# A change to a kernel

A Trainium2 kernel in raw Bass. Each change is traced through the code before it is run; then its result is given, and at the end why.

## The inputs

From the reference program:

~~~python
kernel_name = 'mk_macaron_d1_jaxref_r8_0ca6c4'
~~~

The reference program's inputs, by name, type and shape:

~~~text
L0_attn_x: float32 [8, 512, 128]
L0_attn_Wq: float32 [128, 128]
L0_attn_bq: float32 [128]
L0_attn_Wk: float32 [128, 128]
L0_attn_bk: float32 [128]
L0_attn_Wv: float32 [128, 128]
L0_attn_bv: float32 [128]
L0_attn_gamma: float32 [128]
L0_attn_beta: float32 [128]
L0_ffn_ln_gamma: float32 [128]
L0_ffn_ln_beta: float32 [128]
L0_ffn_router_w: float32 [8, 128]
L0_ffn_gate_up_w: float32 [8, 768, 128]
L0_ffn_down_w: float32 [8, 128, 384]
L0_ffn_shared_gate_up_w: float32 [256, 128]
L0_ffn_shared_down_w: float32 [128, 128]
~~~

## The kernel

This version passes the check below. Parts that the changes do not touch are left out, as marked.

~~~python
import itertools
from collections import namedtuple
from contextlib import ExitStack
import concourse.bass as bass
from concourse import mybir
F32 = mybir.dt.float32
BF16 = mybir.dt.bfloat16
I32 = mybir.dt.int32
ALU = mybir.AluOpType
ACT = mybir.ActivationFunctionType
AX_X = mybir.AxisListType.X
P = 128
D = 128
NT = 32
TB = 4
STEPS = 8
GROUPS = ((3, 3, 2), (7, 1))
LISTS = ((2, 3, 6, 8), (3, 5, 6, 7, 8))
NG = sum(len(g) for g in GROUPS)
FIRST_CHAINS = (0, 1, 2, 3, 5, 8)
LATE = (3,)
EMPTY_AT = ()
RING, XRING = STEPS, 4
NE = 8
FF = 384
FC = FF // P
XW = D + 1
RESULTS = 2 * NT * P
YB = 12
EPS = 1e-5
SCALE = 128 ** -0.5
SLOPE = 0.01
TAKEN = -3.0e38
TAKEN_BELOW = -2.9e38
RSQRT_SEED = float(0x5F3759DF)
KTOP = 32
NSTEP = 3
def sums(counts):
    return tuple(itertools.accumulate(counts, initial=0))
SPARE = NE - 1
Phase = namedtuple("Phase", "layer group steps at lo hi blocks first last")
def phases():
    group = 0
    for layer in range(2):
        for lo, end in itertools.pairwise(sums(GROUPS[layer])):
            listed, at = 0, lo
            for to in (n for n in LISTS[layer] if lo < n <= end):
                last = to == end
                upto = 2 * TB * (to - lo) + (SPARE if last else -SPARE)
                yield Phase(layer, group, end - lo, at, lo, to, upto - listed, at == lo, last)
                listed, at = upto, to
            group += 1
PHASE = tuple(phases())
PHASES = len(PHASE)
FLUSHES = sums(p.last for p in PHASE)
FIRST = sums(p.blocks for p in PHASE)
STEPS_OF = tuple(p.steps for p in PHASE if p.last)
REGION = tuple(TB * n * P + P for n in STEPS_OF)
ROWS = tuple(NE * r + SPARE * P for r in REGION)
ROW0 = sums(ROWS)
GROUP_ROWS = -(-ROW0[-1] // NG)
MOST_B = max(p.blocks for p in PHASE)
Turn = namedtuple("Turn", "a A J p mixed searched routed")
def turns():
    searched = [[None] * EMPTY_AT.count(s) + [s] for s in range(STEPS)]
    a = [None, None, *itertools.chain(*searched), None, None]
    of = [(a[n], a[n - 1], a[n - 2], None if n + 1 == len(a) or a[n + 1] in LATE else a[n + 1]) for n in range(2, len(a))]
    for n, t in enumerate(of):
        yield Turn(*t, *(sum(u[k] is not None for u in of[:n + 1]) for k in (1, 0, 2)))
TURNS = tuple(turns())
ALONE = (0,) + LATE
LAST_G = STEPS_OF[-1]
RUNS = (0, FIRST[len(LISTS[0])], FIRST[-1])
WEAVE = {
    "sp": """
        8 3 2 14 2 2 8 5 35 z1 8 50 z1 7 26 z2 58 5 10 2 4 60 4 2 z1 6 z1 2 z1 3 z6""",
    "pe": """
        z4 1 2 1 1 z1 1 2 z4 1 3 3 z1 2 4 2 9 z1 1 4 2 4 z1 1 4 3 4 z1 2 4 2 4 z1 2 106 3 z1 3 z1 17 3 z1 3 3 3 4 12 3 z1 3 6 1 7 12 4 3 8 z1 21 3 z1 3 z1 3 4
        7 z2 1 z1 3 4 z1 4 z1 3 4 11 1 z1 1 z1 1 1 z5 3 1 3 z1 1 3 4 z1 3 z1 3 4 12 1 z1 1 z1 3 4 z1 4 z1 3 2 8 z2 2 z2 2 19 4 3 6 z1 23 4 3 2 z2""",
    "act": """
        z11 1 2 1 z4 2 2 z6 1 z4 1 5 3 3 z4 6 3 z4 1 4 3 z4 1 6 3 1 11 4 66 z3 3 2 z1 3 9 z3 3 3 z5 1 2 3 9 z3 3 3 z5 3 z4 1 5 10 z3 3 3 2 z4 1 z3 17 z3 3 3
        z1 2 z1 2 5 z8 3 z1 1 z1 2 z8 6 z1 3 8 z8 2 1 1 z1 1 z8 1 z2 1 z7 2 z1 2 z1 1 2 z8 5 z1 3 9 z8 3 z1 1 z1 2 z8 6 z1 3 7 z14 2 1 10 z3 4 3 3 z4 15 2 1
        z1 3 3 3 7 5 6""",
    "dve": """
        z51 1 z3 1 z1 1 z6 1 z14 1 z7 1 z2 1 z1 1 z68 2 z9 1 z7 1 z13 1 z9 1 z4 1 z1 1 z10 1 z14 1 z13 2 z4 1 z1 1 z10 1 z10 1 z4 1 z1 1 z5 1 z2 18 z3 1 z5 1
        z4 1 z7 1 z11 1 1 z1 1 z3 1 z2 1 z3 1 z9 1 z8 1 z11 1 z4 1 z4 1 z3 1 z3 1 z3 1 z7 1 z13 1 1 1 z4 1 z4 1 z7 1 z6 1 z3 1 z9 1 z17 1 z12 1 z3 1 1 z5 1
        z12 1 z3 1 z3 1 z1 1 z6 1 z5 1 z8 1 z13 1 z28 1 z3 1 z4 1 z5 1 z7 1 z7 1 1 z89 2 z9 1 z32 1 z3 1 z4 1 z4 1 z8 1 z3 1 z4 1 z13 1 z40 1 1 1 z5 1 z6 1
        z46 1 z17 1 z2 1 z4 1 z10 1 z2 1 1 z23 1 z1 1 z19 1 1 z2 1 z14 4 z25 1 z16 2 z5 2 z2 30 z7 2 z7 2 z7 3 z7 2 z7 1 z7 1 z8""",
    "pool": """
        z20 1 1 z2 1 z1 1 z2 2 2 z2 4 z1 2 z1 2 z1 3 2 z1 1 z1 2 z1 2 1 1 2 z1 2 2 2 2 z1 4 4 4 4 4 3 5 z1 2 4 4 4 2 2 z1 28 18 6 z1 4 z1 4 z1 2 2 z1 6 8 z1 2
        2 z2 2 1 z2 1 z8 6 4 z1 2 2 2 z2 2 2 z1 6 z1 2 2 1 z5 1 z2 1 5 z1 2 4 2 z1 8 z1 2 2 4 2 z1 1 5 z3 2 6 3 5 z1 4 4""",
}
VALUES, AFTER, AFTER_LATE, PICKS, SHARED, SHARED_LATE = 9, 13, 12, 19, 26, 31
def block_parts(ahead=True):
    for e in range(NE):
        yield e, 4
    for lo, hi in itertools.pairwise(RUNS):
        down = lo
        if ahead:
            yield lo, 0
        for B in range(lo, hi):
            if not ahead:
                yield B, 0
            elif B + 1 < hi:
                yield B + 1, 0
            yield B, 1
            if B > lo and B in FIRST:
                yield B - 1, 3
                down = B
            yield B, 2
            upto = B if B + 1 in FIRST else B - 1
            while down < upto:
                yield down, 3
                down += 1
        yield hi - 1, 3
class Weave:
    def __init__(self, name, kinds, make, ahead=True):
        counts = [[0] * int(w[1:]) if w[0] == "z" else [int(w)] for w in WEAVE[name].split()]
        self.counts = itertools.chain(*counts)
        self.parts = (p for p in block_parts(ahead) if p[1] in kinds)
        self.make = make
    def __call__(self):
        for _ in range(next(self.counts)):
            self.make(*next(self.parts))
    def rest(self):
        assert next(self.counts, None) is None
        for p in self.parts:
            self.make(*p)
def macaron(nc, x, wq, bq, wk, bk, wv, bv, ga, ba, gf, bf, rw, guw, dnw, sguw, sdnw, out, xs, yt):
    ctx = ExitStack()
    with ctx:
        def sb(name, shape, dt=F32):
            return ctx.enter_context(nc.sbuf_tensor(name, shape, dt))
        def sem(name):
            return ctx.enter_context(nc.semaphore(name))
        def bank(name):
            return ctx.enter_context(nc.psum_tensor(name, [P, TB, P], F32))
        ps_g = bank("ps_g0"), bank("ps_g1")
        ps_u, ps_h = bank("ps_u"), bank("ps_h")
        ps_x, ps_y = bank("ps_x"), bank("ps_y")
        w0, w1 = bank("w0"), bank("w1")
        weight_banks = ps_g[0], ps_u, ps_h, ps_x, ps_y, ps_g[1]
        ps_lg = w1[:, 0, 0:TB * NE].rearrange("p (t e) -> p t e", e=NE)
        ps_pf = w1[:, 1, 0:(TB + 1) * NE].rearrange("p (t e) -> p t e", e=NE)
        def ff(t):
            return t[:, 0:FC, :].rearrange("p c f -> p (c f)")
        ident = sb("ident", [P, P])
        upper = sb("upper", [P, P], BF16)
        ones = sb("ones", [P, P], BF16)
        one_f = sb("one_f", [P, P])
        first_w = sb("first_w", [P, NE])
        region0 = sb("region0", [P, NG, NE])
        blk_no = sb("blk_no", [P, MOST_B])
        blk_row = sb("blk_row", [P, MOST_B])
        result_no = sb("result_no", [P, NT, 2], I32)
        pads = sb("pads", [P, NE + SPARE, XW])
        ga_b, ba_b, bv_b = (sb(n, [P, D]) for n in ("ga_b", "ba_b", "bv_b"))
        bq_c, bk_c, gf_c, bf_c = (sb(n, [P, 1]) for n in ("bq_c", "bk_c", "gf_c", "bf_c"))
        raw_gu = sb("raw_gu", [P, NE, 2 * FC, D])
        raw_dn = sb("raw_dn", [P, NE, FF])
        raw_sm = sb("raw_sm", [P, 6, P])
        raw_rw = sb("raw_rw", [NE, D])
        gu_t = sb("gu_t", [P, NE, 2 * FF])
        dn_t = sb("dn_t", [P, NE, FF])
        sm_t = sb("sm_t", [P, 6, P])
        rw_t = sb("rw_t", [P, NE])
        sg_t, su_t, sd_t, wq_t, wk_t, wv_t = (sm_t[:, n, :] for n in range(6))
        xres = sb("xres", [P, NT, D])
        lg_all = sb("lg_all", [P, NT, NE])
        oh_all = sb("oh_all", [P, 2, NT, NE])
        m1_all = sb("m1_all", [P, NT])
        gates = sb("gates", [P, 2, NT])
        run = sb("run", [P, NE])
        bn6 = sb("bn6", [P, NT, 6])
        mv = sb("mv", [P, NT, 2])
        var_e = sb("var_e", [P, NT])
        rstd = sb("rstd", [P, NT])
        nw_t = sb("nw_t", [P, NT])
        nmr = sb("nmr", [P, NT])
        zz = [sb(f"zz{n}", [P, TB, 2, XW]) for n in range(RING)]
        nz_t = sb("nz_t", [P, TB, P])
        sel = sb("sel", [P, 2 * TB + 1, NE], BF16)
        pos = sb("pos", [P, TB, NE])
        r8 = sb("r8", [P, TB, NE])
        r8b = sb("r8b", [P, TB, NE])
        r16 = sb("r16", [P, 2, TB, NE])
        f4 = sb("f4", [P, TB])
        s_idx = [sb(f"s_idx{n}", [P, 2, TB], I32) for n in range(RING)]
        sg = sb("sg", [P, TB * P])
        sh = sb("sh", [P, TB, P])
        yg = [sb(f"yg{n}", [P, TB, 2, D]) for n in range(2)]
        raw_gu_row = raw_gu[:].rearrange("p e c d -> p (e c d)")
        ends_of_yg = sums([TB * 2 * D] * LAST_G)
        yg_last = [raw_gu_row[:, lo:lo + TB * 2 * D].rearrange("p (t c d) -> p t c d", c=2, d=D) for lo in ends_of_yg[:-1]]
        blocks_at = sums([ends_of_yg[-1], 4 * FF, YB * D])[1:]
        h_t = raw_gu_row[:, blocks_at[0]:blocks_at[1]].rearrange("p (k f) -> p k f", k=4)
        yb = raw_gu_row[:, blocks_at[1]:blocks_at[2]].rearrange("p (k d) -> p k d", k=YB)
        xn = [sb(f"xn{n}", [P, TB, D]) for n in range(XRING)]
        xn_t = sb("xn_t", [P, TB, P])
        q_t = sb("q_t", [P, TB, P])
        k_t = sb("k_t", [P, TB, P])
        v = sb("v", [P, TB, D])
        sc = sb("sc", [P, TB, P])
        top = sb("top", [P, TB, KTOP])
        wk_s = sb("wk_s", [P, TB, P])
        nmax = sb("nmax", [P, TB])
        ex = sb("ex", [P, TB, P])
        pr = sb("pr", [P, TB, P])
        psum_p = sb("psum_p", [P, TB])
        rinv = sb("rinv", [P, TB])
        pr_t = sb("pr_t", [P, TB, P])
        o = sb("o", [P, TB, D])
        rr = sb("rr", [P, TB, D])
        rn = sb("rn", [P, TB, D])
        gt = sb("gt", [P, NT, NE])
        g4 = sb("g4", [P, 6, NT])
        cnt = sb("cnt", [P, NE], I32)
        full = sb("full", [P, NE], I32)
        nbk = sb("nbk", [P, NE])
        more = sb("more", [P, NE])
        skip = sb("skip", [P, NE])
        skip_of = sb("skip_of", [P, NE])
        lead = sb("lead", [P, 1])
        listed = sb("listed", [P, NE + 1])
        bend = sb("bend", [P, NE])
        upto = sb("upto", [P, NE + 1])
        cmpb = sb("cmpb", [P, MOST_B, NE])
        cmpb2 = sb("cmpb2", [P, MOST_B, NE])
        be = sb("be", [P, MOST_B])
        bs = sb("bs", [P, MOST_B])
        tab_w = sb("tab_w", [P, FIRST[-1]], I32)
        tab_r = sb("tab_r", [P, FIRST[-1]], I32)
        ends = sb("ends", [P, NG * NE], I32)
        xin = sb("xin", [P, 4, XW])
        idx = sb("idx", [P, YB], I32)
        ws = raw_dn[:].rearrange("p (k e) f -> p k (e f)", k=4)
        x_t = sb("x_t", [P, 2, P])
        sil = sb("sil", [P, 3, FF])
        ld_f, ld_c, ld_sm, ld_qkv, ld_dn = (sem(n) for n in ("ld_f", "ld_c", "ld_sm", "ld_qkv", "ld_dn"))
        ld_gu = [sem(f"ld_gu{n}") for n in range(2)]
        ld_x = [sem(f"ld_x{n}") for n in range(len(FIRST_CHAINS) - 1)]
        cst, pc, pad_z = sem("cst"), sem("pc"), sem("pad_z")
        wt_ps, wt_a, wt_v, wq_ps, wq_v = (sem(n) for n in ("wt_ps", "wt_a", "wt_v", "wq_ps", "wq_v"))
        bn1, ag1, bn2, ag2, bn3, ag3, nw, nw2, nd = (sem(n) for n in ("bn1", "ag1", "bn2", "ag2", "bn3", "ag3", "nw", "nw2", "nd"))
        z_done, ids = sem("z_done"), sem("ids")
        nzT_ps, nzT_sb, lg_ps, lg_sb = (sem(n) for n in ("nzT_ps", "nzT_sb", "lg_ps", "lg_sb"))
        shG, shU, sg_done, shh, shD, xr_done = (sem(n) for n in ("shG", "shU", "sg_done", "shh", "shD", "xr_done"))
        rc, sel_done, pf_ps = (sem(n) for n in ("rc", "sel_done", "pf_ps"))
        scat = [sem(f"scat{n}") for n in range(RING)]
        tl, tl_e, bl, ended, tab, gts, run0, padded = (
            sem(n) for n in ("tl", "tl_e", "bl", "ended", "tab", "gts", "run0", "padded"))
        cb = sem("cb")
        yld = [sem(f"yld{n}") for n in range(2)]
        yld_last = [[sem(f"yld_last{n}_{h}") for h in range(2)] for n in range(LAST_G)]
        xn_done, xnT_ps, xnT_sb, q_ps, q_sb, k_ps, k_sb, v_ps, v_sb = (
            sem(n) for n in ("xn_done", "xnT_ps", "xnT_sb", "q_ps", "q_sb", "k_ps", "k_sb", "v_ps", "v_sb"))
        s_ps, sc_sb, tk, nm_done, ex_done, pr_done, ri_done, prT_ps, prT_sb, o_ps = (
            sem(n) for n in ("s_ps", "sc_sb", "tk", "nm_done", "ex_done", "pr_done", "ri_done", "prT_ps", "prT_sb", "o_ps"))
        o_sb = sem("o_sb")
        lr_done, rr_done, rn_done, rg_done, x2_done = (sem(n) for n in ("lr_done", "rr_done", "rn_done", "rg_done", "x2_done"))
        out_st, spare = sem("out_st"), sem("spare")
        passed = {e: sem(f"passed_{n}") for e, n in (
            (nc.vector.engine, "dve"), (nc.gpsimd.engine, "pool"), (nc.sync.engine, "sp"))}
        xin_ld = [sem(f"xin_ld{k}") for k in range(4)]
        ws_ld = [sem(f"ws_ld{k}") for k in range(4)]
        yst = [sem(f"yst{k}") for k in range(YB)]
        xT_ps, xT_sb, g_ps, u_ps, sil_done, h_done, y_ps, y_sb, idx_cp = (
            sem(n) for n in ("xT_ps", "xT_sb", "g_ps", "u_ps", "sil_done", "h_done", "y_ps", "y_sb", "idx_cp"))
        CREDITS = [(xT_ps, 4), (idx_cp, 4), (xT_sb, 3), (g_ps, 5), (u_ps, 4), (sil_done, 4), (h_done, 5),
                   (y_ps, 8), (y_sb, 6), (shh, 1), (xr_done, 1), (prT_sb, 1), (pr_done, TB), (ex_done, TB),
                   (nm_done, 1), (o_ps, 1), (o_sb, 1), (v_sb, 1), (x2_done, 1), (rn_done, TB), (cb, 2 * 2 * TB)]
        ctx.enter_context(nc.allow_low_precision(reason="rows' numbers are whole and below 2**24, exact in float32"))
        block = ctx.enter_context(nc.Block())
        N_NW = 3 + 3 * NSTEP
        FIRST_NORMS = len(FIRST_CHAINS) - 1
        ROUTE_AT, AFTER_AT = TB, 2 * TB
        N_PICK = 11
        N_ROWS = 4
        N_RC = N_PICK + N_ROWS
        N_TOP = 2 * TB * (KTOP // 8)
        N_SCAT = 2 * TB * 16
        N_CB = 2 * TB
        def apart(eng):
            eng.sem_inc(passed[eng.engine], 1)
        chain_alone, chain_at, rows_before = {}, {}, {}
        c, n_x, n_z = FIRST_NORMS, 0, STEPS
        def alone(p):
            nonlocal c, n_x
            rows_before[c], chain_alone[p] = (n_x, n_z), c
            c, n_x = c + 1, n_x + 1
        for s, f in enumerate(TURNS):
            if f.a in ALONE:
                alone(f.a)
            if f.p is not None or f.J is not None:
                rows_before[c], chain_at[s] = (n_x, n_z), c
                c, n_x, n_z = c + 1, n_x + (f.p is not None), n_z + (f.J is not None)
        ps_us = (ps_u, ps_h)
        def stored_by(B, k):
            return 16 * len(range(k, B, YB))
        def last_results(eng, n, h):
            tile, k = (PHASE[-1].lo + n) * TB, h * (TB // 2)
            rows = yt[2 * P * (tile + k):2 * P * (tile + k + TB // 2)].rearrange("(t p c) d -> p t c d", p=P, c=2)
            eng.dma_start(yg_last[n][:, k:k + TB // 2], rows).then_inc(yld_last[n][h], 16)
        def last_output(eng, n, h):
            tile = (PHASE[-1].lo + n) * TB + h * (TB // 2)
            eng.wait_ge(cb, (STEPS + PHASE[-1].lo + n) * N_CB + 2 * N_CB + (h + 1) * TB)
            eng.dma_start(out[tile:tile + TB // 2].rearrange("t p d -> p t d"), xres[:, tile:tile + TB // 2, :]).then_inc(out_st, 16)
        @block.sync
        def _(sp):
            for s, n in CREDITS:
                sp.sem_inc(s, n)
            def tokens(lo, hi, s):
                sp.dma_start(xres[:, lo:hi, :], x[lo:hi].rearrange("t p d -> p t d")).then_inc(s, 16)
            chains = list(itertools.pairwise(FIRST_CHAINS))
            for n, (lo, hi) in enumerate(chains[:3]):
                tokens(lo * TB, hi * TB, ld_x[n])
            sp.wait_ge(ld_sm, 16 * 3)
            half = NE // 2
            sp.dma_start(raw_gu[:, 0:half], guw[0:half].rearrange("e (c p) d -> p e c d", p=P)).then_inc(ld_gu[0], 16)
            sp.dma_start(raw_dn[:], dnw.rearrange("e p f -> p e f")).then_inc(ld_dn, 16)
            for n, (lo, hi) in enumerate(chains[3:], 3):
                tokens(lo * TB, hi * TB, ld_x[n])
                if n == 3:
                    sp.dma_start(raw_gu[:, half:], guw[half:].rearrange("e (c p) d -> p e c d", p=P)).then_inc(ld_gu[1], 16)
            def fill_spare(g):
                at = ROW0[g] + NE * REGION[g]
                sp.dma_start(xs[at:at + SPARE * P].rearrange("(s p) d -> p s d", p=P), pads[:, NE:, :]).then_inc(spare, 16)
                turn()
            rows, offs = {}, {}
            def several(table, at, n, most):
                _, r = nc.values_load_multi_w_load_instructions(table[0:1, bass.ds(at, n)], [mybir.EngineType.SP], min_val=0, max_val=most,
                                                                skip_runtime_bounds_check_because="the tables are made on the chip from counts within these bounds")
                return r
            def bisect(B):
                return sum(B >= f for f in FIRST) - 1
            def begin(ph):
                sp.wait_ge(tab, ph + 1)
                apart(sp)
                if PHASE[ph].last:
                    sp.wait_ge(padded, FLUSHES[ph + 1] * (16 * NE))
                    apart(sp)
                    sp.wait_ge(spare, 16 * (PHASE[ph].group + 1))
                    apart(sp)
                for J in range(PHASE[ph].at, PHASE[ph].hi):
                    R = PHASE[ph].layer * STEPS + J
                    sp.wait_ge(scat[R % RING], (R // RING + 1) * N_SCAT)
                    apart(sp)
            def read(B, table, regs, most):
                many = min(4, FIRST[bisect(B) + 1] - B)
                regs.update(enumerate(several(table, B, many, most), B))
            def slot(B, part):
                k = B % 4
                ph = bisect(B)
                if part == 0:
                    if B == 0:
                        sp.wait_ge(wt_a, 1 + 2 * NE)
                        sp.wait_ge(wt_v, 1 + NE)
                    if B == FIRST[ph]:
                        begin(ph)
                        read(B, tab_r, rows, ROW0[-1] - P)
                    sp.wait_ge(idx_cp, B + 1)
                    sp.dma_start(xin[:, k, :], xs[bass.ds(rows.pop(B), P), :]).then_inc(xin_ld[k], 16)
                else:
                    if B == FIRST[ph]:
                        read(B, tab_w, offs, (NE - 1) * FF)
                    sp.wait_ge(u_ps, B + 1)
                    sp.dma_start(ws[:, k, :], gu_t[:].rearrange("p e f -> p (e f)")[:, bass.ds(offs.pop(B) * 2, 2 * FF)]).then_inc(ws_ld[k], 16)
                    if (B - FIRST[ph]) % 4 == 2 and B + 2 < FIRST[ph + 1]:
                        read(B + 2, tab_r, rows, ROW0[-1] - P)
                        read(B + 2, tab_w, offs, (NE - 1) * FF)
            turn = Weave("sp", (0, 1), slot, ahead=False)
            def fill_all(g):
                sp.wait_ge(ended, g + 1)
                apart(sp)
                for e in range(0, NE, 4):
                    at = several(ends, g * NE + e, 4, ROW0[-1] - P)
                    for n in range(4):
                        sp.dma_start(xs[bass.ds(at[n], P), :], pads[:, e + n, :]).then_inc(padded, 16)
                    turn()
            def stored(ph):
                for B in range(FIRST[ph + 1], FIRST[ph + 1] + YB):
                    sp.wait_ge(yst[B % YB], stored_by(FIRST[ph + 1], B % YB))
                    apart(sp)
            def results_of(tile):
                return yt[2 * P * tile:2 * P * (tile + TB)].rearrange("(t p c) d -> p t c d", p=P, c=2)
            def results(C, n, tile):
                sp.wait_ge(cb, C * N_CB + N_CB)
                apart(sp)
                sp.dma_start(yg[n][:], results_of(tile)).then_inc(yld[n], 16)
                turn()
            def output(C, tile):
                sp.wait_ge(cb, C * N_CB + 3 * N_CB)
                sp.dma_start(out[tile:tile + TB].rearrange("t p d -> p t d"), xres[:, tile:tile + TB, :]).then_inc(out_st, 16)
                turn()
            sp.wait_ge(pad_z, 1)
            sp.wait_ge(cst, 1)
            fill_spare(0)
            flushes = [ph for ph in range(PHASES) if PHASE[ph].last]
            for layer in range(2):
                here = [ph for ph in flushes if PHASE[ph].layer == layer]
                for ph in here:
                    if PHASE[ph].group:
                        fill_spare(PHASE[ph].group)
                    fill_all(PHASE[ph].group)
                for ph in here:
                    if ph == flushes[-1]:
                        break
                    stored(ph)
                    for J in range(PHASE[ph].lo, PHASE[ph].hi):
                        results(layer * STEPS + J, J % 2, J * TB)
                        if layer and J:
                            output(STEPS + J - 1, J * TB - TB)
            F = PHASE[-1].lo
            output(STEPS + F - 1, F * TB - TB)
            turn.rest()
            stored(PHASES - 1)
            for n in range(LAST_G):
                last_results(sp, n, 0)
            for n in range(LAST_G):
                last_output(sp, n, 0)
            sp.wait_ge(out_st, 16 * (STEPS + LAST_G))
            for k in range(YB):
                sp.wait_ge(yst[k], stored_by(FIRST[-1], k))
        @block.tensor
        def _(pe):
            pe.wait_ge(cst, 1)
            pe.wait_ge(ld_sm, 16 * 3)
            for n in range(3):
                pe.transpose(w0[:, n, :], raw_sm[:, n, :], ident[:])
            pe.transpose(ps_lg[:, 0, :], raw_rw[:], ident[0:NE, 0:NE]).then_inc(wt_ps, 1)
            pe.wait_ge(wt_a, 1)
            pe.wait_ge(wt_v, 1)
            def attention_weights():
                pe.wait_ge(ld_qkv, 16 * 3)
                pe.wait_ge(shh, STEPS + 1)
                prefixes_read(STEPS)
                for n in range(3):
                    t = pe.transpose(w1[:, n, :], raw_sm[:, 3 + n, :], ident[:])
                t.then_inc(wq_ps, 1)
            def prefixes_read(done):
                if done:
                    pe.wait_ge(rc, (done - 1) * N_RC + (N_PICK + 2))
            def turn_p(A, done, keyed):
                pe.wait_ge(pr_done, (A + 2) * TB)
                prefixes_read(done)
                pe.wait_ge(k_sb, keyed)
                pe.wait_ge(shh, done + 1)
                for k in range(TB):
                    t = pe.transpose(w1[:, k, :], pr[:, k, :], ident[:])
                t.then_inc(prT_ps, 1)
            def mix(A):
                pe.wait_ge(prT_sb, A + 2)
                pe.wait_ge(v_sb, A + 2)
                for k in range(TB):
                    t = pe.matmul(w1[:, k, :], pr_t[:, k, :], v[:, k, :], start=True, stop=True)
                t.then_inc(o_ps, 1)
            def turn_x(n, scored, done):
                pe.wait_ge(xn_done, (scored + 1) * TB)
                pe.wait_ge(xr_done, done + 1)
                if scored:
                    pe.wait_ge(sc_sb, scored)
                for k in range(TB):
                    t = pe.transpose(w0[:, k, :], xn[n][:, k, :], ident[:])
                t.then_inc(xnT_ps, 1)
            def turn_z(R, n, turned, valued, done):
                pe.wait_ge(z_done, (R + 1) * TB)
                prefixes_read(done)
                pe.wait_ge(o_sb, turned + 1)
                pe.wait_ge(v_sb, valued + 1)
                pe.wait_ge(shh, R + 1)
                for k in range(TB):
                    t = pe.transpose(w1[:, k, :], zz[n][:, k, 0, 0:D], ident[:])
                t.then_inc(nzT_ps, 1)
            def queries(p):
                pe.wait_ge(wq_v, 1)
                pe.wait_ge(xnT_sb, p + 1)
                pe.matmul(w0[:], wq_t, xn_t[:], start=True, stop=True).then_inc(q_ps, 1)
            def keys(p, R, done):
                pe.wait_ge(v_sb, p + 1)
                pe.wait_ge(shh, done + 1)
                if R is not None:
                    pe.wait_ge(lg_sb, R + 1)
                else:
                    prefixes_read(done)
                pe.matmul(w1[:], wk_t, xn_t[:], start=True, stop=True).then_inc(k_ps, 1)
            def logits(R):
                pe.wait_ge(nzT_sb, R + 1)
                for k in range(TB):
                    t = pe.matmul(ps_lg[:, k, :], nz_t[:, k, :], rw_t[:], start=True, stop=True)
                t.then_inc(lg_ps, 1)
            def values(a, done):
                pe.wait_ge(k_sb, a + 1)
                pe.wait_ge(o_sb, a + 1)
                prefixes_read(done)
                for k in range(TB):
                    t = pe.matmul(w1[:, k, :], xn_t[:, k, :], wv_t, start=True, stop=True)
                t.then_inc(v_ps, 1)
            def scores(a, done):
                pe.wait_ge(q_sb, a + 1)
                pe.wait_ge(k_sb, a + 1)
                pe.wait_ge(xr_done, done + 1)
                for k in range(TB):
                    t = pe.matmul(w0[:, k, :], q_t[:, k, :], k_t[:, k, :], start=True, stop=True)
                t.then_inc(s_ps, 1)
# ... lines 505 to 517 left out
            def prefixes(R, listed):
                pe.wait_ge(sel_done, R + 1)
                pe.wait_ge(shh, R + 2)
                pe.wait_ge(lg_sb, listed)
                pe.matmul(ps_pf, upper[:], sel[:, TB:, :], start=True, stop=False)
                for n in range(1, TB + 1):
                    t = pe.matmul(ps_pf, ones[:], sel[:, TB - n:2 * TB + 1 - n, :], start=False, stop=(n == TB))
                t.then_inc(pf_ps, 1)
            def shared_down(R):
                pe.wait_ge(shh, R + 2)
                for k in range(TB):
                    t = pe.matmul(w0[:, k, :], sh[:, k, :], sd_t, start=True, stop=True)
                t.then_inc(shD, 1)
# ... lines 531 to 546 left out
            def weights(B):
                return pe.value_load(tab_w[0:1, bass.ds(B, 1)], min_val=0, max_val=(NE - 1) * FF)
# ... lines 549 to 598 left out
            for f in TURNS:
# ... lines 600 to 602 left out
                R = None if J is None else STEPS + J
# ... lines 604 to 647 left out
        def _(act):
# ... lines 649 to 662 left out
            def expert(e):
                for n, to in ((0, gu_t[:, e, 0:FF]), (2, dn_t[:, e, :])):
                    use = 3 * e + n
                    act.wait_ge(wt_ps, 2 + use)
                    act.copy(to, ff(weight_banks[use % len(weight_banks)])).then_inc(wt_a, 1)
            def norm_x(p, chain):
                act.wait_ge(nd, chain + 1)
                if p >= XRING:
                    act.wait_ge(rr_done, p - XRING + 1)
                for k in range(TB):
                    act.activation(xn[p % XRING][:, k, :], xres[:, p * TB + k, :], ACT.Identity,
                                   bias=nmr[:, k:k + 1], scale=rstd[:, k:k + 1]).then_inc(xn_done, 1)
                    turn()
            def norm_z(R, tile, col, chain):
                act.wait_ge(nd, chain + 1)
                if R >= RING:
                    act.wait_ge(scat[R % RING], R // RING * N_SCAT)
                for k in range(TB):
                    src = xres[:, tile + k:tile + k + 1, :].broadcast_to([P, 2, D])
                    act.activation(zz[R % RING][:, k, :, 0:D], src, ACT.Identity,
                                   bias=nmr[:, col + k:col + k + 1], scale=rstd[:, col + k:col + k + 1]).then_inc(z_done, 1)
                    turn()
            def first_rows(R):
                norm_z(R, R * TB, R * TB, max(n for n in range(FIRST_NORMS) if FIRST_CHAINS[n] <= R))
            def turn_p(A):
                act.wait_ge(prT_ps, A + 1)
                act.copy(pr_t[:], w1[:]).then_inc(prT_sb, 1)
            def mix(A):
                act.wait_ge(o_ps, A + 2)
                act.wait_ge(ri_done, A + 1)
                if A:
                    act.wait_ge(rr_done, A)
                for k in range(TB):
                    t = act.activation(o[:, k, :], w1[:, k, :], ACT.Copy, scale=rinv[:, k:k + 1])
                t.then_inc(o_sb, 1)
            def turn_x(a):
                act.wait_ge(xnT_ps, a + 1)
                act.copy(xn_t[:], w0[:]).then_inc(xnT_sb, 1)
            def turn_z(R):
                act.wait_ge(nzT_ps, R + 1)
                act.activation(nz_t[:], w1[:], ACT.Identity, bias=bf_c[:], scale=gf_c[:]).then_inc(nzT_sb, 1)
            def queries(a):
                act.wait_ge(q_ps, a + 1)
                act.activation(q_t[:], w0[:], ACT.Identity, bias=bq_c[:]).then_inc(q_sb, 1)
            def keys(a):
                act.wait_ge(k_ps, a + 1)
                act.activation(k_t[:], w1[:], ACT.Identity, bias=bk_c[:]).then_inc(k_sb, 1)
            def logits(R, tile):
                act.wait_ge(lg_ps, R + 1)
                act.copy(lg_all[:, bass.ds(tile, TB), :], ps_lg).then_inc(lg_sb, 1)
            def scores(a):
                act.wait_ge(s_ps, a + 1)
                act.wait_ge(nm_done, a + 1)
                act.wait_ge(ex_done, (a + 1) * TB)
                act.copy(sc[:], w0[:]).then_inc(sc_sb, 1)
            def norm_r(A):
                act.wait_ge(nw2, A * (N_NW + 1) + (N_NW + 1))
                act.wait_ge(x2_done, A + 1)
                for k in range(TB):
                    act.activation(rn[:, k, :], rr[:, k, :], ACT.Identity,
                                   bias=nmr[:, AFTER_AT + k:AFTER_AT + k + 1], scale=rstd[:, AFTER_AT + k:AFTER_AT + k + 1]).then_inc(rn_done, 1)
                    turn()
            def shared(R):
                act.wait_ge(shG, R + 1)
                act.wait_ge(shh, R + 1)
                act.activation(sg[:], w0[:].rearrange("p t d -> p (t d)"), ACT.Silu).then_inc(sg_done, 1)
            def exps(a):
                act.wait_ge(nm_done, a + 2)
                act.wait_ge(pr_done, (a + 1) * TB)
                for k in range(TB):
                    act.activation(ex[:, k, :], sc[:, k, :], ACT.Exp, bias=nmax[:, k:k + 1], scale=SCALE).then_inc(ex_done, 1)
                    turn()
            def gates_of_layer(n):
                for k, count in ((0, 1), (1, 7)):
                    act.wait_ge(tl, n * 9 + count)
                    t, s = ((gt[:], gt[:]), (g4[:, 4, :], g4[:, 3, :]))[k]
                    act.activation(t, s, ACT.Exp).then_inc(tl_e, 1)
                    turn()
# ... lines 741 to 832 left out
        def _(dve):
            dve.memset(pads[:, :, 0:D], 0.0).then_inc(pad_z, 1)
            def expert(e):
                use = 3 * e + 1
                dve.wait_ge(wt_ps, 2 + use)
                dve.tensor_copy(gu_t[:, e, FF:2 * FF], ff(weight_banks[use % len(weight_banks)])).then_inc(wt_v, 1)
            def row(t):
                return t.rearrange("p t d -> p (t d)")
            def res(tile, k):
                return row(xres[:, bass.ds(tile + k, 1), :])
            def links(chain, at):
                n = [0]
                def link(ins, by=1):
                    n[0] += by
                    ins.then_inc(chain, by)
                    dve.wait_ge(chain, at + n[0])
                return link, n
            def stats(src, lo, bn, ag, at, turn=lambda: None):
                for k in range(TB):
                    dve.bn_stats(bn6[:, lo + k, :], src(k)).then_inc(bn, 1)
                    turn()
                for k in range(TB):
                    dve.wait_ge(bn, at + (k + 1))
                    apart(dve)
                    dve.bn_aggr(mv[:, lo + k, :], bn6[:, lo + k, :]).then_inc(ag, 1)
            def stats_before(a, tile):
                dve.wait_ge(cb, a * N_CB + 3 * N_CB)
                apart(dve)
                stats(lambda k: res(tile, k), 0, bn1, ag1, a * TB, turn)
            def stats_after(A):
                dve.wait_ge(rr_done, A + 1)
                apart(dve)
                stats(lambda k: rr[:, k, :], AFTER_AT, bn2, ag2, A * TB, turn)
            def stats_route(R, A, tile):
                dve.wait_ge(x2_done, A + 2)
                apart(dve)
                stats(lambda k: res(tile, k), ROUTE_AT, bn3, ag3, R * TB, turn)
            N_NORM = 2 + 3 * NSTEP
            def newton(n, chain, at, lo, mid, hi):
# ... lines 872 to 883 left out
                if n == 1:
                    u = dve.tensor_scalar(y.bitcast(I32), w.bitcast(I32), -0.5, RSQRT_SEED, ALU.mult, ALU.add)
                elif n % 3 == 2:
                    u = dve.scalar_tensor_tensor(t, y, -0.5, y, ALU.mult, ALU.mult)
# ... lines 888 to 894 left out
            def centre(lo, hi, done):
                dve.scalar_tensor_tensor(nmr[:, lo:hi], mv[:, lo:hi, 0], -1.0, rstd[:, lo:hi], ALU.mult, ALU.mult).then_inc(done, 1)
            def norms_after(n, A):
                if n == 0:
                    dve.wait_ge(ag2, A * TB + TB)
                if n < N_NORM:
                    newton(n, nw2, A * (N_NW + 1), AFTER_AT, AFTER_AT + TB, AFTER_AT + TB)
                else:
                    centre(AFTER_AT, AFTER_AT + TB, nw2)
            def first_stats(R):
                if R in FIRST_CHAINS:
                    dve.wait_ge(ld_x[FIRST_CHAINS.index(R)], 16)
                stats(lambda k: res(R * TB, k), R * TB, bn3, ag3, R * TB, turn)
            def first_norms(J, lo, hi):
                dve.wait_ge(ag3, hi)
                for m in range(N_NORM):
                    newton(m, nw, J * N_NW, lo, lo, hi)
                    turn()
                centre(lo, hi, nd)
                turn()
            def bc(t):
                return t.rearrange("p (t o) -> p t o", o=1).broadcast_to([P, TB, NE])
            def tokens(t):
                return t.rearrange("p (o e) -> p o e", o=1).broadcast_to([P, TB, NE])
# ... lines 919 to 951 left out
            def shared(R):
                dve.wait_ge(shU, R + 1)
                dve.wait_ge(sg_done, R + 1)
                dve.tensor_tensor(sh[:].rearrange("p t d -> p (t d)"), sg[:], w1[:].rearrange("p t d -> p (t d)"),
                                  ALU.mult).then_inc(shh, 1)
                turn()
# ... lines 958 to 972 left out
            def shared_joins(R, tile):
                dve.wait_ge(shD, R + 1)
                xr = xres[:, bass.ds(tile, TB), :]
                dve.scalar_tensor_tensor(xr, w0[:], 0.5, xr, ALU.mult, ALU.add).then_inc(xr_done, 1)
                turn()
            def gates_of_layer(l):
                chained, n = links(tl, l * 9)
                def link(ins):
                    chained(ins)
                    turn()
# ... lines 983 to 997 left out
            def region(g):
                return row(region0[:, bass.ds(g, 1), :])
            def region_ends(g):
                dve.tensor_copy(ends[:, bass.ds(g * NE, NE)], run[:]).then_inc(ended, 1)
# ... lines 1002 to 1006 left out
                def link(ins):
                    chained(ins)
                    turn()
                bn = blk_no[:, 0:nb].rearrange("p (b o) -> p b o", o=1).broadcast_to([P, nb, NE])
                def every(t):
                    return t.rearrange("p (o e) -> p o e", o=1).broadcast_to([P, nb, NE])
# ... lines 1013 to 1042 left out
            def after_step(layer, J):
                for ph in range(PHASES):
                    f = PHASE[ph]
                    if (f.layer, f.hi) == (layer, J + 1):
                        if f.last:
                            region_ends(f.group)
                        block_list(ph)
                        if f.last and f.group + 1 < NG:
                            start_group(f.group + 1)
            def start_group(g):
                dve.tensor_copy(run[:], region(g)).then_inc(run0, 1)
                dve.wait_ge(run0, g + 1)
            def combine(C, n, tile):
                dve.wait_ge(yld[n], (C - n) * 8 + 16)
                join(C, yg[n], tile)
            def join(C, y, tile):
                for c in range(2):
                    for k in range(TB):
                        if c:
                            dve.wait_ge(cb, C * N_CB + (2 * N_CB + k + 1))
                        joined(y, tile, c, k)
                        turn()
            def joined(y, tile, c, k):
                dve.scalar_tensor_tensor(res(tile, k), y[:, k, c, :], gates[:, c, bass.ds(tile + k, 1)],
                                         res(tile, k), ALU.mult, ALU.add).then_inc(cb, 1)
            def last_joins(n, h):
                J = PHASE[-1].lo + n
                dve.wait_ge(yld_last[n][h], 16)
                for c in range(2):
                    for k in range(h * (TB // 2), (h + 1) * (TB // 2)):
                        if c:
                            dve.wait_ge(cb, (STEPS + J) * N_CB + 2 * N_CB + h * (TB // 2) + k + 1)
                        joined(yg_last[n], J * TB, c, k)
            def leaky(A, n):
                dve.wait_ge(o_sb, A + 2)
                dve.scalar_tensor_tensor(o[:], o[:], SLOPE, o[:], ALU.mult, ALU.max).then_inc(lr_done, 1)
                dve.wait_ge(lr_done, A + 1)
                dve.wait_ge(rn_done, A * TB + TB)
                dve.tensor_tensor(rr[:], o[:], xn[n][:], ALU.add).then_inc(rr_done, 1)
                turn()
            def values(a):
                dve.wait_ge(v_ps, a + 1)
                dve.wait_ge(o_ps, a + 1)
                dve.tensor_tensor(v[:], w1[:], bv_b[:].rearrange("p (o d) -> p o d", o=1).broadcast_to([P, TB, D]),
                                  ALU.add).then_inc(v_sb, 1)
            def search(a, between):
                n = 0
                dve.wait_ge(sc_sb, a + 1)
                apart(dve)
                for r in range(KTOP // 8):
                    at = a * N_TOP + 2 * TB * r
                    src = wk_s if r else sc
                    eight = slice(8 * r, 8 * r + 8)
                    for k in range(TB):
                        if r:
                            dve.wait_ge(tk, at + (k + 1 - TB))
                            apart(dve)
                        dve.max(top[:, k, eight], src[:, k, :]).then_inc(tk, 1)
                        between(n)
                        n += 1
                    for k in range(TB):
                        dve.wait_ge(tk, at + (k + 1))
                        apart(dve)
                        dve.match_replace(wk_s[:, k, :], top[:, k, eight], src[:, k, :], TAKEN).then_inc(tk, 1)
                        between(n)
                        n += 1
                    if r == 0:
                        dve.tensor_scalar(nmax[:], top[:, :, 0], -SCALE, None, ALU.mult).then_inc(nm_done, 1)
            def probabilities(a):
                for k in range(TB):
                    dve.wait_ge(tk, a * N_TOP + (N_TOP - TB + k + 1))
                    dve.wait_ge(ex_done, a * TB + (TB + k + 1))
                    dve.scalar_tensor_tensor(pr[:, k, :], wk_s[:, k, :], TAKEN_BELOW, ex[:, k, :], ALU.is_lt, ALU.mult,
                                             accum_out=psum_p[:, k:k + 1]).then_inc(pr_done, 1)
                    turn()
                dve.wait_ge(pr_done, a * TB + 2 * TB)
                dve.reciprocal(rinv[:], psum_p[:]).then_inc(ri_done, 1)
                dve.wait_ge(ri_done, a + 1)
            def slot(B, part):
                if part == 4:
                    expert(B)
                    return
                k4, k = B % 4, B % 2
                dve.wait_ge(u_ps, B + 5)
                dve.wait_ge(sil_done, B + 5)
                dve.wait_ge(y_ps, B + 5)
                dve.tensor_tensor(h_t[:, k4, :], sil[:, B % 3, :], ff(ps_us[k]), ALU.mult).then_inc(h_done, 1)
            turn = Weave("dve", (2, 4), slot)
            def route(R):
                tile = R * TB
                for m in range(N_PICK + 1):
                    pick(m, R, tile)
                shared(R)
                for m in range(N_ROWS):
                    rows(m, R, s_idx[R % RING], tile)
                after_step(0, R)
                shared_joins(R, tile)
            def first_chain(n):
                lo, hi = FIRST_CHAINS[n], FIRST_CHAINS[n + 1]
                for J in range(lo, hi):
                    first_stats(J)
                first_norms(n, lo * TB, hi * TB)
            first_chain(0)
            dve.wait_ge(wt_ps, 1)
            dve.tensor_copy(rw_t[:], ps_lg[:, 0, :]).then_inc(wt_v, 1)
            turn()
            dve.wait_ge(cst, 1)
            start_group(0)
            for R in range(STEPS):
                if R + 1 in FIRST_CHAINS[:-1]:
                    first_chain(FIRST_CHAINS.index(R + 1))
                route(R)
            dve.wait_ge(ld_c, 16 * 5)
            dve.wait_ge(wq_ps, 1)
            dve.tensor_copy(sm_t[:, 3:6, :], w1[:, 0:3, :]).then_inc(wq_v, 1)
            turn()
            gates_of_layer(0)
            dve.wait_ge(gts, 1)
            def norms(n, J, p, R):
                if n == 0:
                    for b, ag in ((p, ag1), (R, ag3)):
                        if b is not None:
                            dve.wait_ge(ag, b * TB + TB)
                lo, hi = 0 if p is not None else ROUTE_AT, ROUTE_AT + TB if R is not None else ROUTE_AT
                if n == N_NORM:
                    centre(lo, hi, nd)
                    return
                if n == 1:
                    if p is not None:
                        dve.wait_ge(xn_done, rows_before[J][0] * TB)
                    dve.wait_ge(z_done, rows_before[J][1] * TB)
                newton(n, nw, J * N_NW, lo, ROUTE_AT, hi)
            def before(p):
                combine(p, p % 2, p * TB)
                stats_before(p, p * TB)
            def rows_now(p):
                for m in range(N_NORM + 1):
                    norms(m, chain_alone[p], p, None)
                    turn()
            for s, f in enumerate(TURNS):
                a, A, Jr, p = f[:4]
                if a in ALONE:
                    before(a)
                    rows_now(a)
                if p is not None:
                    before(p)
                R, rt = (None, None) if Jr is None else (STEPS + Jr, Jr * TB)
                after = AFTER if a is not None else AFTER_LATE
                if R is not None:
                    stats_route(R, Jr, rt)
                def between(m):
                    if m <= N_NORM and s in chain_at:
                        norms(m, chain_at[s], p, R)
                    if m == VALUES and a is not None:
                        values(a)
                    if m == after and A is not None:
                        leaky(A, A % XRING)
                    if m == after + 1 and A is not None:
                        stats_after(A)
                    if after + 2 <= m <= after + 2 + N_NORM and A is not None:
                        norms_after(m - (after + 2), A)
                    if PICKS <= m <= PICKS + N_PICK and R is not None:
                        pick(m - PICKS, R, rt)
                    if m == (SHARED if a is not None else SHARED_LATE) and R is not None:
                        shared(R)
                    turn()
                if a is not None:
                    search(a, between)
                    probabilities(a)
                else:
                    for m in range(N_TOP):
                        between(m)
                if R is not None:
                    for m in range(N_ROWS):
                        rows(m, R, s_idx[R % RING], rt)
                    shared_joins(R, rt)
                if Jr is not None:
                    after_step(1, Jr)
            gates_of_layer(1)
            dve.wait_ge(gts, 2)
            for J in range(PHASE[-1].lo):
                combine(STEPS + J, J % 2, J * TB)
            turn.rest()
            for n in range(LAST_G):
                for h in range(2):
                    last_joins(n, h)
        @block.gpsimd
        def _(pool):
            pool.memset(upto[:], 0.0)
            pool.memset(listed[:], 0.0)
            pool.memset(sel[:], 0.0).then_inc(pc, 1)
            pool.memset(one_f[:], 1.0).then_inc(pc, 1)
            pool.memset(ones[:], 1.0).then_inc(pc, 1)
            pool.wait_ge(pc, 3)
            pool.affine_select(out=ident[:], in_=one_f[:], compare_op=ALU.is_equal, fill=0.0, base=0,
                               pattern=[[-1, P]], channel_multiplier=1)
            pool.affine_select(out=upper[:], in_=ones[:], compare_op=ALU.is_ge, fill=0.0, base=-1,
                               pattern=[[1, P]], channel_multiplier=-1)
            def count(t, pattern, base=0, rows=0):
                return pool.iota(t, pattern=pattern, base=base, channel_multiplier=rows, allow_small_or_imprecise_dtypes=True)
            count(first_w[:], [[-1, NE]], NE)
            for g in range(NG):
                count(region0[:, g, :], [[REGION[g], NE]], ROW0[g])
            count(blk_row[:], [[P, MOST_B]])
            count(blk_no[:], [[1, MOST_B]])
            count(result_no[:], [[2 * P, NT], [1, 2]], 0, 2)
            count(pads[:, :, D].bitcast(I32), [[P, NE + SPARE]], RESULTS, 1).then_inc(pc, 1)
            pool.wait_ge(pc, 4)
            pool.nop().then_inc(cst, 1)
            def wide(t):
                return t[:].rearrange("p (o d) -> p o d", o=1).broadcast_to([P, TB, D])
            def number(R, n, tile):
                pool.wait_ge(rc, R * N_RC + N_RC)
                apart(pool)
                pool.tensor_copy(zz[n][:, :, :, D].bitcast(I32), result_no[:, tile:tile + TB, :]).then_inc(ids, 1)
                pool.wait_ge(ids, R + 1)
                apart(pool)
            def scatter(n, turn=lambda: None):
                for k in range(TB):
                    for c in range(2):
                        pool.indirect_dma_start(xs, bass.IndirectOffsetOnAxis(s_idx[n][:, c, k:k + 1], 0),
                                                zz[n][:, k, c, :], None).then_inc(scat[n], 16)
                        turn()
            def attended(A, tile):
                pool.wait_ge(rn_done, A * TB + 2 * TB)
                pool.tensor_tensor(rn[:], rn[:], wide(ga_b), ALU.mult).then_inc(rg_done, 1)
                pool.wait_ge(rg_done, A * 2 + 1)
                pool.tensor_tensor(rn[:], rn[:], wide(ba_b), ALU.add).then_inc(rg_done, 1)
                pool.wait_ge(rg_done, A * 2 + 2)
                xr = xres[:, bass.ds(tile, TB), :]
                pool.tensor_tensor(xr, xr, rn[:], ALU.add).then_inc(x2_done, 1)
                turn()
            def slot(B, part):
                k4, ky = B % 4, B % YB
                if part == 0:
                    pool.wait_ge(xT_ps, B + 5)
                    if B >= YB:
                        pool.wait_ge(yst[ky], stored_by(B, ky))
                    apart(pool)
                    pool.tensor_copy(idx[:, ky:ky + 1], xin[:, k4, D:D + 1].bitcast(I32)).then_inc(idx_cp, 1)
                else:
                    pool.wait_ge(y_sb, B + 7)
                    pool.wait_ge(idx_cp, B + 5)
                    apart(pool)
                    pool.indirect_dma_start(yt, bass.IndirectOffsetOnAxis(idx[:, ky:ky + 1], 0),
                                            yb[:, ky, :], None).then_inc(yst[ky], 16)
            turn = Weave("pool", (0, 3), slot)
            for R in range(STEPS):
                number(R, R % RING, R * TB)
                turn()
                scatter(R % RING, turn)
            pool.wait_ge(ld_c, 16 * 5)
            for a, A, J, *_ in TURNS:
                if A is not None:
                    attended(A, A * TB)
                if J is not None:
                    number(STEPS + J, J % RING, J * TB)
                    turn()
                    scatter(J % RING, turn)
            turn.rest()
def kernel(L0_attn_x, L0_attn_Wq, L0_attn_bq, L0_attn_Wk, L0_attn_bk, L0_attn_Wv, L0_attn_bv, L0_attn_gamma,
           L0_attn_beta, L0_ffn_ln_gamma, L0_ffn_ln_beta, L0_ffn_router_w, L0_ffn_gate_up_w, L0_ffn_down_w,
           L0_ffn_shared_gate_up_w, L0_ffn_shared_down_w):
    import numpy as np
    import concourse.bacc as bacc
    from concourse.bass_utils import run_bass_kernel_spmd
    nc = bacc.Bacc("TRN2", target_bir_lowering=False, num_devices=1)
    given = dict(x=np.ascontiguousarray(L0_attn_x).reshape(NT, P, D), wq=L0_attn_Wq, bq=L0_attn_bq, wk=L0_attn_Wk,
                 bk=L0_attn_bk, wv=L0_attn_Wv, bv=L0_attn_bv, ga=L0_attn_gamma, ba=L0_attn_beta, gf=L0_ffn_ln_gamma,
                 bf=L0_ffn_ln_beta, rw=L0_ffn_router_w, guw=L0_ffn_gate_up_w, dnw=L0_ffn_down_w,
                 sguw=L0_ffn_shared_gate_up_w, sdnw=L0_ffn_shared_down_w)
    arrays = {f"in_{n}": np.ascontiguousarray(a) for n, a in given.items()}
    args = [nc.dram_tensor(n, a.shape, mybir.dt.from_np(a.dtype), kind="ExternalInput").ap() for n, a in arrays.items()]
    out = nc.dram_tensor("out", (NT, P, D), F32, kind="ExternalOutput").ap()
    xs = nc.dram_tensor("rows", (NG * GROUP_ROWS, XW), F32).ap()
    yt = nc.dram_tensor("results", (RESULTS + (NE + SPARE) * P, D), F32).ap()
    macaron(nc, *args, out, xs, yt)
    r = run_bass_kernel_spmd(nc, [arrays], core_ids=[0])
    return r.results[0]["out"].reshape(L0_attn_x.shape)
~~~

## The check

Each version is built for the chip and then run in the instruction-level simulator with its race detector on. The run must end, and the outputs must be finite and agree with the reference within bounds. A version can fail by a data race, a semaphore race, a deadlock, NaN or inf, wrong values, a read of memory that it has not written, or a refusal by the build. The simulator fills memory that was never written with NaN and refuses most reads of bytes that still belong to an earlier tile.

## Change 1, to the kernel above

~~~diff
--- before.py
+++ after.py
@@ -236,6 +236,7 @@
         ws = raw_dn[:].rearrange("p (k e) f -> p k (e f)", k=4)
         x_t = sb("x_t", [P, 2, P])
         sil = sb("sil", [P, 3, FF])
+        still = sb("still", [P, 350], I32)
         ld_f, ld_c, ld_sm, ld_qkv, ld_dn = (sem(n) for n in ("ld_f", "ld_c", "ld_sm", "ld_qkv", "ld_dn"))
         ld_gu = [sem(f"ld_gu{n}") for n in range(2)]
         ld_x = [sem(f"ld_x{n}") for n in range(len(FIRST_CHAINS) - 1)]
@@ -1251,6 +1252,8 @@
             pool.nop().then_inc(cst, 1)
             def wide(t):
                 return t[:].rearrange("p (o d) -> p o d", o=1).broadcast_to([P, TB, D])
+            def apart_in_time():
+                pool.iota(still[:], pattern=[[1, 350]], base=0, channel_multiplier=0)
             def number(R, n, tile):
                 pool.wait_ge(rc, R * N_RC + N_RC)
                 apart(pool)
@@ -1262,6 +1265,7 @@
                     for c in range(2):
                         pool.indirect_dma_start(xs, bass.IndirectOffsetOnAxis(s_idx[n][:, c, k:k + 1], 0),
                                                 zz[n][:, k, c, :], None).then_inc(scat[n], 16)
+                        apart_in_time()
                         turn()
             def attended(A, tile):
                 pool.wait_ge(rn_done, A * TB + 2 * TB)
@@ -1286,6 +1290,7 @@
                     apart(pool)
                     pool.indirect_dma_start(yt, bass.IndirectOffsetOnAxis(idx[:, ky:ky + 1], 0),
                                             yb[:, ky, :], None).then_inc(yst[ky], 16)
+                    apart_in_time()
             turn = Weave("pool", (0, 3), slot)
             for R in range(STEPS):
                 number(R, R % RING, R * TB)
~~~

### Trace

1. Hunks in order.
   - Hunk 1 allocates `still`, int32 `[P, 350]`, after `sil`.
   - Hunk 2 defines `apart_in_time()`, one Pool `iota` over all of `still`.
   - Hunk 3 calls it after each scatter DMA, before `turn()`. The DMA touches `xs`, `zz[n]`, `s_idx[n]` and `scat[n]`.
   - Hunk 4 calls it after each result DMA in `slot`. That DMA touches `yt`, `yb`, `idx` and `yst[ky]`.

2. Does `still` fit? The limit is about 208 KiB per partition. Phase blocks are 9, 22, 31, 23, 17, 16, 8, 22, 15, so `FIRST[-1]` = 163 and `MOST_B` = 31. Running totals of listed sizes, in declaration order:
   - constants through `result_no` (without the `blk_` pair) 1984; `pads` +7740 = 9724; vectors 11276.
   - `raw_gu` 35852; `raw_dn` 48140; `raw_sm`, `raw_rw` 51724.
   - `gu_t` 76300; `dn_t` 88588; `sm_t`, `rw_t` 91692; `xres` 108076.
   - routing and norm state 113100; eight `zz` of 4128 give 146124; `nz_t` through `s_idx` 149228.
   - `sg`, `sh` 153324; `yg` 161516; `xn` 169708; `xn_t` through `sc` 179948.
   - `top` through `pr_t` 188700; `o`, `rr`, `rn` 194844; `gt` through `upto` 196936.
   - `MOST_B` arrays (496 + 1984) 199416; tables 200720; `ends` 200880; `xin`, `idx` 202992; `x_t` 204016; `sil` 208624.
   - `still` 1400: 210024.

   That leaves about 2,800 bytes. Rounding every tensor up to 32 bytes adds roughly 400, mostly from the `[P, 1]` and `[P, TB]` tensors. It still fits.

3. Is the new instruction legal? `still[:]` has 350 elements and the pattern is `[[1, 350]]`, base 0, multiplier 0, so values run 0 to 349 and are identical on every partition. The output is int32 in SBUF. The Trainium skill's "GPSIMD Engine Reference" names GPSIMD as the engine for `iota`, and PSUM is not involved. The precision flag used by `count` serves its float outputs; here the dtype is int32 and every value is exact. Scope is also sound: the helper is defined before its callers run.

4. Who else touches `still`? No printed line reads it, and no view aliases it: `yg_last`, `h_t` and `yb` cut `raw_gu`, while `ws` cuts `raw_dn`. Never-written bytes cannot be consumed here.

5. Could consecutive writes of `still` race with each other? At R = 0, k = 0, c = 0 the queue holds DMA, `iota`, perhaps a slot; c = 1 brings another DMA and `iota`. No increment or wait names the first `iota`. There are 2 × 64 + 163 − 1 = 290 such repeats. All writes come from Pool with the same access pattern. "GPSIMD Engine Reference" warns that consecutive Pool instructions are no barrier between Q7 cores, the hazard being a read of partitions another core wrote. Here core k writes partitions 16k to 16k+15 in every `iota` and starts its next share after finishing its own. The overlapping bytes therefore always belong to the same core, and nothing reads them. The write pair is ordered per core; whether the detector takes that order as given is the remaining doubt.

6. Does an `iota` disturb its neighbours' semaphores? It carries no increment. `scat[n]` still gains 8 × 16 = 128 = `N_SCAT` per use; for R = 8, slot 0, `begin` expects 256, unchanged. `yst[ky]` gains 16 per block: B = 12, ky = 0, waits for `stored_by(12, 0)` = 16, the increment of B = 0. In the last trip, B = 162, ky = 6, the wait is for 16 × 13 = 208 from B = 6, 18, …, 150.

7. Could the delay let source bytes change under a DMA? `norm_z` rewrites `zz[R % RING]` only after the slot's full `scat` count. `idx[:, ky]` is rewritten after `yst[ky]` reaches its full count. Both are completion waits, so a slower Pool moves them later but does not weaken them. The `xin` slot waits `idx_cp`, which is incremented by the copy itself. Part of the `rows` and `slot` code for other engines is left out and is unchanged by the diff.

8. Could the delay deadlock? `apart_in_time` waits for nothing and finishes by itself. The `Weave` count is also unchanged: one `turn()` follows each scatter, and `slot` consumes one part per call. Every Pool wait keeps its position among the others, so no new cycle arises. Sharing the port pair with VectorE costs time only.

9. Weighing: space closes in step 2, legality in step 3, existing ordering in steps 6 to 8. The riskiest access is the repeated `pool.iota(still[:], ...)` without a wait. It is closed by the single writing engine and identical per-core footprint, with no reader. The forecast is a pass, with the detector's handling of same-engine writes as the main reservation.

Verdict before the run: it passes the check (chance of passing: 77 in 100).

### Result

The version failed with a data race.

~~~text
RaceCondition: Single-core race (core 0)
WRITE(still) without proper synchronization with prior op WRITE(still) which is Pool instruction #25, but this WRITE is only synchronized with Pool instructions through #23.
Prior Instruction I-17612 :  PL Iota out=[dt.int32@still_set:[[350, 128], [1, 350]]] pattern=[[1, 350]] base=0 channel_multiplier=0 
Current Instruction I-17616 :  PL Iota out=[dt.int32@still_set:[[350, 128], [1, 350]]] pattern=[[1, 350]] base=0 channel_multiplier=0 
~~~

## Trying a fix

Step 5 names this pair: the prior `iota` I-17612 is Pool #25, while I-17616, which writes `still` again, is synchronized only through #23. Same-core order is no substitute for a wait. Each `iota` must count its completion and wait for the previous count; hunk 2's helper covers both callers.

~~~diff
--- before.py
+++ after.py
@@ -252,4 +252,5 @@
             sem(n) for n in ("tl", "tl_e", "bl", "ended", "tab", "gts", "run0", "padded"))
         cb = sem("cb")
+        still_done = sem("still_done")
         yld = [sem(f"yld{n}") for n in range(2)]
         yld_last = [[sem(f"yld_last{n}_{h}") for h in range(2)] for n in range(LAST_G)]
@@ -1253,6 +1254,8 @@
             def wide(t):
                 return t[:].rearrange("p (o d) -> p o d", o=1).broadcast_to([P, TB, D])
+            still_before = itertools.count()
             def apart_in_time():
-                pool.iota(still[:], pattern=[[1, 350]], base=0, channel_multiplier=0)
+                pool.wait_ge(still_done, next(still_before))
+                pool.iota(still[:], pattern=[[1, 350]], base=0, channel_multiplier=0).then_inc(still_done, 1)
             def number(R, n, tile):
                 pool.wait_ge(rc, R * N_RC + N_RC)
~~~

Call n, counted from 0, waits for n completions and adds one, so each write of `still` follows the previous one, and each increment follows the wait that did not count it. The last count is 291. The wait names only Pool instructions already issued, so it cannot deadlock. One semaphore is added and no SBUF. A fault that the first race hid is the remaining risk, and a small one. Chance of passing: 91 in 100.

The patched version passed the check.

The run confirms that the pair of `iota` writes is ordered and that no other fault shows; the patched version was not run on a chip. The patch cures the reported fault: each write of `still` waits for the completion of the one before it. That same-core order is no substitute for a wait holds for the detector; by the page's per-core order, the bytes of `still` on a chip come out the same without the wait. The patch keeps both calls from the change and gives up only the overlap between one `iota`'s unfinished shares and the Pool instructions behind the next one's wait.

## Why change 1 failed

The deciding rule shows in the message: two Pool writes of one region need a completion wait or an explicit drain between them, and queue order is not enough. Before the change `still` did not exist. The repeated Pool writes of `rn` in `attended` were already separated by waits on `rg_done`.

On a chip no harm follows. Every iota has the same start partition and pattern, so core k rewrites its own partitions. The GPSIMD page says a core starts its next share after finishing the previous one. The values are identical and nothing reads `still`. The page and the message differ here; the chip was not run.

The trace in hindsight. Step 5 went wrong. It found the exact pair, "No increment or wait names the first `iota`", then let "The write pair is ordered per core" stand in for a synchronisation, leaving the detector's rule as a "remaining doubt". Step 9 then called the access "closed by the single writing engine", which treated an open doubt as closed, although it still listed the detector as its main reservation. The page's per-core argument bears on harm to the chip, not on what the race detector accepts.

The printed code showed the stricter discipline: `attended` writes `rn` twice on Pool and puts `pool.wait_ge(rg_done, A * 2 + 1)` between, although both operations cover the same partitions. There the second operation also reads `rn`; in the printed lines `rg_done` orders Pool's own instructions on `rn`, the third one's read included.

The deciding counts hold on recount: 163 blocks, 291 calls and so 290 repeats, and 208 for B = 162. Steps 6 to 8 rightly find no weakened wait on the old buffers, but they do not settle the order of the writes to the new one.

To carry over. When a Pool compute instruction writes bytes that an earlier Pool compute instruction wrote, as a repeated write to one fixed buffer does, look for a wait between them that covers the earlier one's completion. The same engine, the same partitions and the absence of a reader may spare the chip but do not satisfy the race detector.
